# Reordering the value/residual projection on the tensor engine and moving the output epilogue to the next vector step in a hand-synchronised attention pipeline

A Trainium2 kernel in raw Bass, reviewed for correctness before it was run.

## The reference

~~~python
import numpy as np
import jax
import jax.numpy as jnp
def _softmax(x, axis=-1):
    return jax.nn.softmax(x, axis=axis)
def _gelu(x):
    return jax.nn.gelu(x, approximate=True)
def _silu(x):
    return jax.nn.silu(x)
def _sigmoid(x):
    return jax.nn.sigmoid(x)
def _layernorm(x, axis=-1, eps=1e-05):
    m = jnp.mean(x, axis=axis, keepdims=True)
    v = jnp.var(x, axis=axis, keepdims=True)
    return (x - m) / jnp.sqrt(v + eps)
def _scatter_add(tgt, idx, src, axis=0):
    return tgt.at[idx].add(src)
def _segment_sum(src, seg, n):
    return jax.ops.segment_sum(src, seg, n)
kernel_name = 'mk_rec_standalone_d1_rec_r8_585824'
def setup_inputs(seed: int=0):
    np.random.seed(seed)
    _w = jnp.asarray
    def _rec_inputs():
        import jax
        import jax.numpy as jnp
        _rk = jax.random.key(seed)
        r_x = -0.000154596 + 0.999967 * jax.random.normal(jax.random.fold_in(_rk, 1), (2048, 64, 128), jnp.float32)
        return r_x
    r_x = _rec_inputs()
    def _L0_rec_setup():
        import jax, jax.numpy as jnp
        import numpy as np
        B, F, E = (2048, 64, 128)
        ATT_D, HEADS = (32, 4)
        def _split_heads(t):
            b, f, _ = t.shape
            return t.reshape(b, f, HEADS, ATT_D).transpose(2, 0, 1, 3)
        key = jax.random.key(seed)
        k0, k1, k2, k3, k4 = jax.random.split(key, 5)
        return {'x': jax.random.normal(k0, (B, F, E), dtype=jnp.float32), 'W_query': jax.random.normal(k1, (E, ATT_D * HEADS), dtype=jnp.float32) * 0.05, 'W_key': jax.random.normal(k2, (E, ATT_D * HEADS), dtype=jnp.float32) * 0.05, 'W_value': jax.random.normal(k3, (E, ATT_D * HEADS), dtype=jnp.float32) * 0.05, 'W_res': jax.random.normal(k4, (E, ATT_D * HEADS), dtype=jnp.float32) * 0.05}
    _L0_rec_all = _L0_rec_setup()
    _L0_rec_in = {k: v for k, v in _L0_rec_all.items() if k in ('W_query', 'W_key', 'W_value', 'W_res')}
    del _L0_rec_all
    return {'r_x': r_x, 'L0_rec_W_query': _L0_rec_in['W_query'], 'L0_rec_W_key': _L0_rec_in['W_key'], 'L0_rec_W_value': _L0_rec_in['W_value'], 'L0_rec_W_res': _L0_rec_in['W_res']}
def reference(r_x, L0_rec_W_query, L0_rec_W_key, L0_rec_W_value, L0_rec_W_res):
    import jax
    import jax.numpy as jnp
    def _L0_rec_ref(x, W_query, W_key, W_value, W_res):
        import jax, jax.numpy as jnp
        import numpy as np
        B, F, E = (2048, 64, 128)
        ATT_D, HEADS = (32, 4)
        def _split_heads(t):
            b, f, _ = t.shape
            return t.reshape(b, f, HEADS, ATT_D).transpose(2, 0, 1, 3)
        q = _split_heads(jnp.einsum('bfe,ed->bfd', x, W_query))
        k = _split_heads(jnp.einsum('bfe,ed->bfd', x, W_key))
        v = _split_heads(jnp.einsum('bfe,ed->bfd', x, W_value))
        scores = jnp.einsum('hbqd,hbkd->hbqk', q, k)
        attn = jax.nn.softmax(scores, axis=-1)
        out = jnp.einsum('hbqk,hbkd->hbqd', attn, v)
        out = out.transpose(1, 2, 0, 3).reshape(x.shape[0], x.shape[1], HEADS * ATT_D)
        out = out + jnp.einsum('bfe,ed->bfd', x, W_res)
        return jax.nn.relu(out)
    y = _L0_rec_ref(r_x, L0_rec_W_query, L0_rec_W_key, L0_rec_W_value, L0_rec_W_res)
    return y
_drawn_inputs = setup_inputs
def setup_inputs(seed=0):
    import zlib
    import numpy as np
    out = dict(_drawn_inputs(seed))
    spreads = {}
    factors = {}
    for name, (base, spread) in spreads.items():
        noise = np.random.default_rng([zlib.crc32(name.encode()), seed]).standard_normal(out[name].shape)
        drawn = base * np.exp(spread * noise) if base else spread * noise
        out[name] = jnp.asarray(drawn.astype(out[name].dtype))
    for name, factor in factors.items():
        out[name] = (out[name] * factor).astype(out[name].dtype)
    return out
~~~

## The kernel before

This version passed the check below.

~~~python
from contextlib import ExitStack
import concourse.bass as bass
from concourse import mybir
F32 = mybir.dt.float32
F32R = mybir.dt.float32r
ALU = mybir.AluOpType
ACT = mybir.ActivationFunctionType
AX_X = mybir.AxisListType.X
P = 128
HEADS = 4
PAIRS = HEADS // 2
TILES = 2
SEQS = 2
BANK = 512
def attention_program(nc, x, w_query, w_key, w_value, w_res, out):
    B, F, E = x.shape
    D = w_query.shape[1] // HEADS
    COLS = HEADS * D
    assert E == P and COLS == P and F * SEQS == P and D * HEADS == P
    GROUPS = B // (SEQS * TILES)
    assert GROUPS * SEQS * TILES == B and GROUPS % 2 == 0 and GROUPS >= 8
    SCORES = HEADS * F
    VONE = 2 * D + 2
    BLOCKS = TILES * SEQS * PAIRS
    TOK = TILES * P
    x_groups = x.rearrange("(g t s) f e -> g (s f) t e", t=TILES, s=SEQS)
    out_groups = out.rearrange("(g t s) f e -> g (s f) t e", t=TILES, s=SEQS)
    with ExitStack() as ctx:
        def sb(name, shape, dt=F32):
            return ctx.enter_context(nc.sbuf_tensor(name, shape, dt))
        def bank(name):
            return ctx.enter_context(nc.psum_tensor(name, [P, BANK], F32))
        def sem(name):
            return ctx.enter_context(nc.semaphore(name))
        ident = sb("ident", [P, P])
        w_raw = sb("w_raw", [P, 4, COLS])
        w_hi = sb("w_hi", [P, 4, COLS], F32R)
        w_lo = sb("w_lo", [P, 4, COLS], F32R)
        x_in = sb("x_in", [P, 2, TILES, E])
        x_hi = [sb(f"x_hi{i}", [P, TOK], F32R) for i in range(2)]
        x_lo = [sb(f"x_lo{i}", [P, TOK], F32R) for i in range(2)]
        y = sb("y", [P, 2, TILES, COLS])
        q_t = sb("q_t", [P, TOK])
        k_diag = sb("k_diag", [P, TILES * SEQS, HEADS, F])
        v_diag = sb("v_diag", [P, BLOCKS, VONE])
        row_max = sb("row_max", [P, TILES * HEADS])
        shifted = sb("shifted", [P, TILES * SCORES])
        probs = sb("probs", [P, TILES * SCORES])
        probs_t = sb("probs_t", [P, TILES * PAIRS, P])
        inv_sum = sb("inv_sum", [P, TILES * HEADS])
        attn = sb("attn", [P, TILES * COLS])
        ps_x, ps_q, ps_k, ps_s, ps_pt, ps_o = [bank(f"ps_{n}") for n in ("x", "q", "k", "s", "pt", "o")]
        ps_vr = [bank(f"ps_vr{i}") for i in range(2)]
        w_loaded = sem("w_loaded")
        x_loaded = [sem(f"x_loaded{i}") for i in range(2)]
        y_stored = [sem(f"y_stored{i}") for i in range(2)]
        ident_zero, ident_ready = sem("ident_zero"), sem("ident_ready")
        diag_zero, ones_ready = sem("diag_zero"), sem("ones_ready")
        whi_ready, wlo_ready = sem("whi_ready"), sem("wlo_ready")
        xt_done, q_done, k_done, vr_done = sem("xt_done"), sem("q_done"), sem("k_done"), sem("vr_done")
        s_done, pt_done, o_done = sem("s_done"), sem("pt_done"), sem("o_done")
        xhi_ready, xlo_ready = sem("xhi_ready"), sem("xlo_ready")
        q_ready, k_ready = sem("q_ready"), sem("k_ready")
        v_ready = sem("v_ready")
        max_ready, shifted_ready, probs_ready = sem("max_ready"), sem("shifted_ready"), sem("probs_ready")
        pt_ready, inv_ready, attn_ready = sem("pt_ready"), sem("inv_ready"), sem("attn_ready")
        sum_ready, y_ready = sem("sum_ready"), sem("y_ready")
        block = ctx.enter_context(nc.Block())
        def run(engine, step, first):
            for g in range(first, 4):
                step(g, g % 2)
            with engine.Fori(2, GROUPS // 2 - 1) as i:
                for parity in range(2):
                    step(i * 2 + parity, parity)
            for g in range(GROUPS - 2, GROUPS + 2):
                step(g, g % 2)
        def has(g, least=0):
            return not isinstance(g, int) or least <= g < GROUPS
        def dma_count(g, parity):
            return (g - parity) * 8 + 16
        def heads_of(ap):
            return ap.rearrange("p (t w q j d) -> p t w q j d", t=TILES, w=2, q=PAIRS, j=2)
        @block.sync
        def _(sp):
            def load(g, parity):
                sp.dma_start(x_in[:, parity], x_groups[g]).then_inc(x_loaded[parity], 16)
            load(0, 0)
            load(1, 1)
            def step(g, parity):
                if has(g + 2):
                    if has(g, 0):
                        sp.wait_ge(xt_done, g + 1)
                    load(g + 2, parity)
                if has(g - 2):
                    sp.wait_ge(y_ready, g - 1)
                    sp.dma_start(out_groups[g - 2], y[:, parity]).then_inc(y_stored[parity], 16)
            run(sp, step, 0)
            for parity in range(2):
                sp.wait_ge(y_stored[parity], 8 * GROUPS)
        @block.gpsimd
        def _(pool):
            nc.gpsimd.memset(ident[:, :], 0.0).then_inc(ident_zero, 1)
            pool.wait_ge(ident_zero, 1)
            nc.gpsimd.affine_select(out=ident[:, :], in_=ident[:, :], compare_op=ALU.not_equal, fill=1.0, base=0,
                                    pattern=[[-1, P]], channel_multiplier=1).then_inc(ident_ready, 1)
        @block.tensor
        def _(pe):
            def transpose_x(g, parity):
                pe.wait_ge(x_loaded[parity], dma_count(g, parity))
                for t in range(TILES):
                    last = nc.tensor.transpose(ps_x[:, t * P:(t + 1) * P], x_in[:, parity, t, :], ident[:, :])
                last.then_inc(xt_done, 1)
            def project_qk(g, parity):
                pe.wait_ge(xlo_ready, g + 1)
                for w, ps, done in ((0, ps_q, q_done), (1, ps_k, k_done)):
                    nc.tensor.matmul(ps[:, 0:TOK], w_hi[:, w, :], x_hi[parity][:, :], start=True, stop=False)
                    nc.tensor.matmul(ps[:, 0:TOK], w_lo[:, w, :], x_hi[parity][:, :], start=False, stop=False)
                    nc.tensor.matmul(ps[:, 0:TOK], w_hi[:, w, :], x_lo[parity][:, :], start=False,
                                     stop=True).then_inc(done, 1)
            def step(g, parity):
                if has(g):
                    pe.wait_ge(q_ready, g + 1)
                    pe.wait_ge(k_ready, g + 1)
                    if has(g, 1):
                        pe.wait_ge(shifted_ready, g)
                    for t in range(TILES):
                        for s in range(SEQS):
                            last = nc.tensor.matmul(
                                ps_s[s * F:(s + 1) * F, t * SCORES:(t + 1) * SCORES],
                                q_t[:, t * P + s * F:t * P + (s + 1) * F],
                                k_diag[:, t * SEQS + s, :, :].rearrange("p h f -> p (h f)"), start=True, stop=True)
                    last.then_inc(s_done, 1)
                if has(g - 1):
                    pe.wait_ge(probs_ready, g)
                    if has(g - 1, 1):
                        pe.wait_ge(pt_ready, g - 1)
                    for c in range(TILES * PAIRS):
                        last = nc.tensor.transpose(ps_pt[:, c * P:(c + 1) * P], probs[:, c * P:(c + 1) * P],
                                                   ident[:, :])
                    last.then_inc(pt_done, 1)
                if has(g + 1):
                    project_qk(g + 1, 1 - parity)
                if has(g + 2):
                    transpose_x(g + 2, parity)
                if has(g - 1):
                    pe.wait_ge(pt_ready, g)
                    pe.wait_ge(v_ready, g)
                    if has(g - 1, 1):
                        pe.wait_ge(attn_ready, g - 1)
                    for t in range(TILES):
                        for q in range(PAIRS):
                            for s in range(SEQS):
                                c = t * PAIRS + q
                                last = nc.tensor.matmul(
                                    ps_o[s * F:(s + 1) * F, c * VONE:(c + 1) * VONE],
                                    probs_t[:, c, s * F:(s + 1) * F],
                                    v_diag[:, (t * SEQS + s) * PAIRS + q, :], start=True, stop=True)
                    last.then_inc(o_done, 1)
                if has(g):
                    if has(g, 2):
                        pe.wait_ge(sum_ready, g - 1)
                    vr, hi, lo = ps_vr[parity], x_hi[parity], x_lo[parity]
                    w_vr_hi = w_hi[:, 2:4, :].rearrange("p w c -> p (w c)")
                    w_vr_lo = w_lo[:, 2:4, :].rearrange("p w c -> p (w c)")
                    for t in range(TILES):
                        cols, tok = slice(t * 2 * COLS, (t + 1) * 2 * COLS), slice(t * P, (t + 1) * P)
                        nc.tensor.matmul(vr[:, cols], hi[:, tok], w_vr_hi, start=True, stop=False)
                        nc.tensor.matmul(vr[:, cols], hi[:, tok], w_vr_lo, start=False, stop=False)
                        last = nc.tensor.matmul(vr[:, cols], lo[:, tok], w_vr_hi, start=False, stop=True)
                    last.then_inc(vr_done, 1)
            pe.wait_ge(ident_ready, 1)
            transpose_x(0, 0)
            pe.wait_ge(wlo_ready, 1)
            project_qk(0, 0)
            transpose_x(1, 1)
            pe.wait_ge(diag_zero, 1)
            pe.wait_ge(ones_ready, 1)
            run(pe, step, 0)
        @block.scalar
        def _(act):
            def copy_k(g):
                act.wait_ge(k_done, g + 1)
                for h in range(HEADS):
                    rows = slice(h * D, (h + 1) * D)
                    last = nc.scalar.copy(k_diag[rows, :, h, :],
                                          ps_k[rows, 0:TOK].rearrange("p (b f) -> p b f", f=F))
                last.then_inc(k_ready, 1)
            def copy_v(g, parity):
                blocks = v_diag[:, :, :].rearrange("p (t s q) c -> p t s q c", t=TILES, s=SEQS)
                act.wait_ge(vr_done, g + 1)
                for s in range(SEQS):
                    for j in range(2):
                        last = nc.scalar.copy(blocks[j * F:(j + 1) * F, :, s, :, j * D:(j + 1) * D],
                                              heads_of(ps_vr[parity][:, :])[s * F:(s + 1) * F, :, 0, :, j, :])
                last.then_inc(v_ready, 1)
            def copy_xhi(g, parity):
                act.wait_ge(xt_done, g + 1)
                if has(g - 2):
                    act.wait_ge(vr_done, g - 1)
                nc.scalar.copy(x_hi[parity][:, :], ps_x[:, 0:TOK]).then_inc(xhi_ready, 1)
            def step(g, parity):
                if has(g - 1):
                    act.wait_ge(pt_done, g)
                    nc.scalar.copy(probs_t[:, :, :].rearrange("p c q -> p (c q)"), ps_pt[:, :]).then_inc(pt_ready, 1)
                if has(g + 1):
                    copy_k(g + 1)
                if has(g):
                    act.wait_ge(shifted_ready, g + 1)
                    nc.scalar.activation(probs[:, :], shifted[:, :], ACT.Exp).then_inc(probs_ready, 1)
                if has(g + 2):
                    copy_xhi(g + 2, parity)
                if has(g):
                    copy_v(g, parity)
            for n, w in enumerate((w_query, w_key, w_value, w_res)):
                act.dma_start(w_raw[:, n, :], w).then_inc(w_loaded, 16)
            act.wait_ge(w_loaded, 64)
            nc.scalar.copy(w_hi[:, :, :], w_raw[:, :, :]).then_inc(whi_ready, 1)
            copy_xhi(0, 0)
            act.wait_ge(diag_zero, 1)
            copy_k(0)
            copy_xhi(1, 1)
            run(act, step, 0)
        @block.vector
        def _(dve):
            def split_xlo(g, parity):
                dve.wait_ge(xhi_ready, g + 1)
                nc.vector.tensor_tensor(x_lo[parity][:, :], ps_x[:, 0:TOK], x_hi[parity][:, :].bitcast(F32),
                                        ALU.subtract).then_inc(xlo_ready, 1)
            def copy_q(g):
                dve.wait_ge(q_done, g + 1)
                nc.vector.tensor_copy(q_t[:, :], ps_q[:, 0:TOK]).then_inc(q_ready, 1)
            def step(g, parity):
                scores = ps_s[:, :].rearrange("p (h f) -> p h f", f=F)
                if has(g):
                    dve.wait_ge(s_done, g + 1)
                    nc.vector.reduce_max(row_max[:, :], scores, AX_X).then_inc(max_ready, 1)
                if has(g - 2):
                    dve.wait_ge(sum_ready, g - 1)
                    nc.vector.tensor_scalar(y[:, parity], y[:, parity], 0.0, None, ALU.max).then_inc(y_ready, 1)
                if has(g):
                    dve.wait_ge(max_ready, g + 1)
                    if has(g, 1):
                        dve.wait_ge(probs_ready, g)
                    nc.vector.tensor_tensor(shifted[:, :].rearrange("p (h f) -> p h f", f=F), scores,
                                            row_max[:, :].unsqueeze(2).to_broadcast([P, TILES * HEADS, F]),
                                            ALU.subtract).then_inc(shifted_ready, 1)
                if has(g + 1):
                    copy_q(g + 1)
                if has(g - 1):
                    sums = ps_o[:, 0:TILES * PAIRS * VONE].rearrange("p (c w) -> p c w", w=VONE)
                    dve.wait_ge(o_done, g)
                    nc.vector.reciprocal(inv_sum[:, :].rearrange("p (c j) -> p c j", j=2),
                                         sums[:, :, 2 * D:]).then_inc(inv_ready, 1)
                    dve.wait_ge(inv_ready, g)
                    nc.vector.tensor_tensor(
                        attn[:, :].rearrange("p (c j d) -> p c j d", j=2, d=D),
                        sums[:, :, 0:2 * D].rearrange("p c (j d) -> p c j d", j=2),
                        inv_sum[:, :].rearrange("p (c j) -> p c j", j=2).unsqueeze(3)
                        .to_broadcast([P, TILES * PAIRS, 2, D]),
                        ALU.mult).then_inc(attn_ready, 1)
                    dve.wait_ge(attn_ready, g)
                    if has(g - 1, 2):
                        dve.wait_ge(y_stored[1 - parity], dma_count(g - 3, 1 - parity))
                    res = ps_vr[1 - parity][:, :].rearrange("p (t w c) -> p t w c", t=TILES, w=2)[:, :, 1, :]
                    nc.vector.tensor_tensor(y[:, 1 - parity], res,
                                            attn[:, :].rearrange("p (t c) -> p t c", t=TILES),
                                            ALU.add).then_inc(sum_ready, 1)
                if has(g + 2):
                    split_xlo(g + 2, parity)
            nc.vector.memset(k_diag[:, :, :, :], 0.0)
            nc.vector.memset(v_diag[:, :, :], 0.0).then_inc(diag_zero, 1)
            dve.wait_ge(diag_zero, 1)
            nc.vector.memset(v_diag[0:F, :, 2 * D:2 * D + 1], 1.0)
            nc.vector.memset(v_diag[F:P, :, 2 * D + 1:VONE], 1.0).then_inc(ones_ready, 1)
            dve.wait_ge(whi_ready, 1)
            nc.vector.tensor_tensor(w_lo[:, :, :], w_raw[:, :, :], w_hi[:, :, :].bitcast(F32),
                                    ALU.subtract).then_inc(wlo_ready, 1)
            split_xlo(0, 0)
            copy_q(0)
            split_xlo(1, 1)
            run(dve, step, 0)
_INS = ["r_x", "L0_rec_W_query", "L0_rec_W_key", "L0_rec_W_value", "L0_rec_W_res"]
def kernel(**inputs):
    import numpy as _np
    import concourse.bacc as _bacc
    from concourse import mybir as _mybir
    from concourse.bass_utils import run_bass_kernel_spmd as _run
    nc = _bacc.Bacc("TRN2", target_bir_lowering=False, num_devices=1)
    arrays, args = {}, []
    for name in _INS:
        a = _np.ascontiguousarray(inputs[name])
        arrays[f"in_{name}_dram"] = a
        args.append(nc.dram_tensor(f"in_{name}_dram", a.shape, _mybir.dt.from_np(a.dtype), kind="ExternalInput").ap())
    shape = inputs["r_x"].shape
    out = nc.dram_tensor("out_0_dram", shape, _mybir.dt.float32, kind="ExternalOutput").ap()
    attention_program(nc, *args, out)
    r = _run(nc, [arrays], core_ids=[0])
    return r.results[0]["out_0_dram"]
~~~

## The change

The change tightens the software pipeline of a raw-semaphore multi-head attention kernel. The tensor engine now issues the value/residual projection of group `g` before the probability-times-value matmuls of group `g-1`, so it has work while `probs_t` is copied out and the scalar engine gets its projection earlier. The vector engine's normalise-and-add-residual epilogue moves from the end of step `g` to the start of step `g+1`, reindexed from `g-1` to `g-2`. On the vector engine `split_xlo` of step `g` then no longer waits for the output matmuls of the same step.

~~~diff
--- before.py
+++ after.py
@@ -141,8 +141,20 @@
                 if has(g + 1):
                     project_qk(g + 1, 1 - parity)
                 if has(g + 2):
                     transpose_x(g + 2, parity)
+                if has(g):
+                    if has(g, 2):
+                        pe.wait_ge(sum_ready, g - 1)
+                    vr, hi, lo = ps_vr[parity], x_hi[parity], x_lo[parity]
+                    w_vr_hi = w_hi[:, 2:4, :].rearrange("p w c -> p (w c)")
+                    w_vr_lo = w_lo[:, 2:4, :].rearrange("p w c -> p (w c)")
+                    for t in range(TILES):
+                        cols, tok = slice(t * 2 * COLS, (t + 1) * 2 * COLS), slice(t * P, (t + 1) * P)
+                        nc.tensor.matmul(vr[:, cols], hi[:, tok], w_vr_hi, start=True, stop=False)
+                        nc.tensor.matmul(vr[:, cols], hi[:, tok], w_vr_lo, start=False, stop=False)
+                        last = nc.tensor.matmul(vr[:, cols], lo[:, tok], w_vr_hi, start=False, stop=True)
+                    last.then_inc(vr_done, 1)
                 if has(g - 1):
                     pe.wait_ge(pt_ready, g)
                     pe.wait_ge(v_ready, g)
                     if has(g - 1, 1):
@@ -155,20 +167,8 @@
                                     ps_o[s * F:(s + 1) * F, c * VONE:(c + 1) * VONE],
                                     probs_t[:, c, s * F:(s + 1) * F],
                                     v_diag[:, (t * SEQS + s) * PAIRS + q, :], start=True, stop=True)
                     last.then_inc(o_done, 1)
-                if has(g):
-                    if has(g, 2):
-                        pe.wait_ge(sum_ready, g - 1)
-                    vr, hi, lo = ps_vr[parity], x_hi[parity], x_lo[parity]
-                    w_vr_hi = w_hi[:, 2:4, :].rearrange("p w c -> p (w c)")
-                    w_vr_lo = w_lo[:, 2:4, :].rearrange("p w c -> p (w c)")
-                    for t in range(TILES):
-                        cols, tok = slice(t * 2 * COLS, (t + 1) * 2 * COLS), slice(t * P, (t + 1) * P)
-                        nc.tensor.matmul(vr[:, cols], hi[:, tok], w_vr_hi, start=True, stop=False)
-                        nc.tensor.matmul(vr[:, cols], hi[:, tok], w_vr_lo, start=False, stop=False)
-                        last = nc.tensor.matmul(vr[:, cols], lo[:, tok], w_vr_hi, start=False, stop=True)
-                    last.then_inc(vr_done, 1)
             pe.wait_ge(ident_ready, 1)
             transpose_x(0, 0)
             pe.wait_ge(wlo_ready, 1)
             project_qk(0, 0)
@@ -229,8 +229,26 @@
             def copy_q(g):
                 dve.wait_ge(q_done, g + 1)
                 nc.vector.tensor_copy(q_t[:, :], ps_q[:, 0:TOK]).then_inc(q_ready, 1)
             def step(g, parity):
+                if has(g - 2):
+                    sums = ps_o[:, 0:TILES * PAIRS * VONE].rearrange("p (c w) -> p c w", w=VONE)
+                    dve.wait_ge(o_done, g - 1)
+                    nc.vector.reciprocal(inv_sum[:, :].rearrange("p (c j) -> p c j", j=2),
+                                         sums[:, :, 2 * D:]).then_inc(inv_ready, 1)
+                    dve.wait_ge(inv_ready, g - 1)
+                    nc.vector.tensor_tensor(
+                        attn[:, :].rearrange("p (c j d) -> p c j d", j=2, d=D),
+                        sums[:, :, 0:2 * D].rearrange("p c (j d) -> p c j d", j=2),
+                        inv_sum[:, :].rearrange("p (c j) -> p c j", j=2).unsqueeze(3)
+                        .to_broadcast([P, TILES * PAIRS, 2, D]),
+                        ALU.mult).then_inc(attn_ready, 1)
+                    dve.wait_ge(attn_ready, g - 1)
+                    if has(g - 2, 2):
+                        dve.wait_ge(y_stored[parity], dma_count(g - 4, parity))
+                    res = ps_vr[parity][:, :].rearrange("p (t w c) -> p t w c", t=TILES, w=2)[:, :, 1, :]
+                    nc.vector.tensor_tensor(y[:, parity], res, attn[:, :].rearrange("p (t c) -> p t c", t=TILES),
+                                            ALU.add).then_inc(sum_ready, 1)
                 scores = ps_s[:, :].rearrange("p (h f) -> p h f", f=F)
                 if has(g):
                     dve.wait_ge(s_done, g + 1)
                     nc.vector.reduce_max(row_max[:, :], scores, AX_X).then_inc(max_ready, 1)
@@ -245,27 +263,8 @@
                                             row_max[:, :].unsqueeze(2).to_broadcast([P, TILES * HEADS, F]),
                                             ALU.subtract).then_inc(shifted_ready, 1)
                 if has(g + 1):
                     copy_q(g + 1)
-                if has(g - 1):
-                    sums = ps_o[:, 0:TILES * PAIRS * VONE].rearrange("p (c w) -> p c w", w=VONE)
-                    dve.wait_ge(o_done, g)
-                    nc.vector.reciprocal(inv_sum[:, :].rearrange("p (c j) -> p c j", j=2),
-                                         sums[:, :, 2 * D:]).then_inc(inv_ready, 1)
-                    dve.wait_ge(inv_ready, g)
-                    nc.vector.tensor_tensor(
-                        attn[:, :].rearrange("p (c j d) -> p c j d", j=2, d=D),
-                        sums[:, :, 0:2 * D].rearrange("p c (j d) -> p c j d", j=2),
-                        inv_sum[:, :].rearrange("p (c j) -> p c j", j=2).unsqueeze(3)
-                        .to_broadcast([P, TILES * PAIRS, 2, D]),
-                        ALU.mult).then_inc(attn_ready, 1)
-                    dve.wait_ge(attn_ready, g)
-                    if has(g - 1, 2):
-                        dve.wait_ge(y_stored[1 - parity], dma_count(g - 3, 1 - parity))
-                    res = ps_vr[1 - parity][:, :].rearrange("p (t w c) -> p t w c", t=TILES, w=2)[:, :, 1, :]
-                    nc.vector.tensor_tensor(y[:, 1 - parity], res,
-                                            attn[:, :].rearrange("p (t c) -> p t c", t=TILES),
-                                            ALU.add).then_inc(sum_ready, 1)
                 if has(g + 2):
                     split_xlo(g + 2, parity)
             nc.vector.memset(k_diag[:, :, :, :], 0.0)
             nc.vector.memset(v_diag[:, :, :], 0.0).then_inc(diag_zero, 1)
~~~

## The check

The check is the build for the chip, then a run in the instruction-level simulator with its race detector on. The run must end, and the outputs must be finite and agree with the reference within bounds. The ways it can end:

A. it passes
B. a data race: two accesses to the same memory (SBUF, PSUM or DRAM) that nothing orders, a PSUM bank conflict among them
C. a semaphore race: a wait that different increments can meet, or an increment or clear that is not ordered with a wait and can change what the wait sees
D. deadlock or hang: instructions wait on each other for ever, whether the build finds the cycle, the simulator stops, or the run times out
E. NaN or inf turns up in an output or on the way
F. wrong values: finite, but they differ from the reference by more than the check allows
G. a read of memory that was never written or still holds another tile's data, or an access out of bounds
H. the build refuses the kernel: no space, an operand or instruction that the hardware rules do not allow, or a check of the builder such as low-precision accumulation
I. the chip stops the program with an error

## The review, before the run

In the new order, PE step g issues scores(g), the probs transpose(g-1), project_qk(g+1), transpose_x(g+2), vr(g) and o(g-1). DVE step g runs the epilogue(g-2), max(g), relu(g-2), shifted(g), copy_q(g+1) and split_xlo(g+2). ACT and SP are unchanged.

**`v_diag` (least trusted).** This is a single buffer with no parity.
- It is written by `copy_v(g)` on ACT and read by o(g) on PE.
- Read after write holds: o(g-1) has `pe.wait_ge(v_ready, g)`.
- For write after read, `copy_v(g)` must not start before o(g-1) has finished reading. Its only own wait is `act.wait_ge(vr_done, g + 1)`.
- Before the change o(g-1) preceded vr(g) on PE. The Trainium skill's TensorE page says matmuls complete in program order, so `vr_done` also proved that o(g-1) was done.
- Now vr(g) comes first and `vr_done` says nothing about o(g-1).

The other waits ACT passes before `copy_v(g)` do not restore the order:
- `pt_done >= g` is the transpose(g-1), before o(g-1) on PE.
- `k_done >= g+2` is project_qk(g+1), also before it.
- `xt_done >= g+3` is transpose_x(g+2), also before it.
- `shifted_ready >= g+1` comes from DVE step g, whose newest output wait is `dve.wait_ge(o_done, g - 1)`, which covers only o(g-2).

At g=1, PE raises `vr_done` to 2 and then starts the eight matmuls of o(0) reading `v_diag`. ACT sees `vr_done >= 2`, runs `copy_xhi(3)`, then writes group 1's values into the same `v_diag` rows and columns. No semaphore path connects the two. The same holds in every later step up to g = GROUPS-1. If the write lands early, group g-1 is multiplied by group g's values. A wait on `o_done >= g` in `copy_v` for g >= 1 would restore the order without a cycle.

**`ps_vr[parity]`.** vr(g) waits `sum_ready >= g-1`, so the residual read of g-2 is done. `copy_v(g-2)` is covered by the `v_ready >= g-1` wait before o(g-2). The ACT and DVE reads of one bank are ordered, since epilogue(g) waits for o(g), which waits for `copy_v(g)`. Safe.

**`ps_o`, `inv_sum`, `attn`.** o(g-1) waits `attn_ready >= g-1`. Reciprocal, multiply and add are separated by waits on `inv_ready` and `attn_ready`. The add of g-3 is finished before `attn` is rewritten, because step g-1's relu waits `sum_ready >= g-2`. Safe.

**`y`.** The new `y_stored[parity]` wait uses `dma_count(g - 4, parity)`, which at g=4 is 16, the first store on that parity. The relu waits for the sum, and the store waits for `y_ready`. Safe.

**`x_hi`, `x_lo`, `ps_x`.** `copy_xhi(g+2)` still waits for vr(g). `split_xlo(g+2)` follows `xhi_ready`. transpose_x(g+2) follows the `xlo_ready` wait of project_qk(g+1). Safe.

**`q_t`, `k_diag`, `ps_s`, `shifted`, `probs`, `probs_t`.** Their orders are untouched. In particular `copy_k(g+1)` follows project_qk(g+1), which follows scores(g). `probs_t` is rewritten by the copy in ACT step g, after transpose(g-1), which follows o(g-2) on PE. Safe.

**Deadlock.** vr(g) needs sum(g-2) at the top of DVE step g. That needs o(g-2) from PE step g-1, which needs attn(g-3) from DVE step g-1. Each of these edges goes backward in steps or to the epilogue at the start of the same DVE step, which waits on other engines only for earlier steps. No cycle.

**Counts and tail.** The epilogue runs for g-2 = 0..GROUPS-1, the last at step GROUPS+1, so `sum_ready`, `attn_ready`, `inv_ready` and `y_ready` each reach GROUPS. SP's final wait is unchanged.

**Shapes, dtypes, initialisation.** The moved expressions are the same, with parity renamed consistently. The memsets of `v_diag` still precede PE's use. Numerics are unchanged apart from the possible overwrite.

Chances: A 4, B 88, C 1, D 2, E 0.5, F 3.5, G 0.5, H 0.5, I 0.
Forecast: B

## The result

The version failed with a data race.

~~~text
RaceCondition: Single-core race (core 0)
WRITE(v_diag) without proper synchronization with prior op READ(v_diag) which is PE instruction #51, but this WRITE is only synchronized with PE instructions through #50.
Prior Instruction I-197 :  PE Matmult wait:S[v_ready]>=1 out=[dt.float32@ps_o_set:[[512, 64], [1, 66]]] in=[dt.float32@v_diag_set:[[528, 128], [1, 66]], dt.float32@probs_t_set:[[512, 128], [1, 64]]] start_tensor_calc=True stop_tensor_calc=True tile_size=(128, 64) tile_position=(0, 0) 
Current Instruction I-522 : ACT TensorCopy wait:S[vr_done]>=2 out=[dt.float32@v_diag_set:[[528, 64], [264, 2], [66, 2], [1, 32]]] in=[dt.float32@ps_vr1_set:[[512, 64], [256, 2], [64, 2], [1, 32]]] 
~~~

## The repair

A later version passed the same check. Against the failing version:

~~~diff
--- before.py
+++ after.py
@@ -40,9 +40,9 @@
         x_hi = [sb(f"x_hi{i}", [P, TOK], F32R) for i in range(2)]
         x_lo = [sb(f"x_lo{i}", [P, TOK], F32R) for i in range(2)]
         y = sb("y", [P, 2, TILES, COLS])
+        v_diag = [sb(f"v_diag{i}", [P, BLOCKS, VONE]) for i in range(2)]
         q_t = sb("q_t", [P, TOK])
         k_diag = sb("k_diag", [P, TILES * SEQS, HEADS, F])
-        v_diag = sb("v_diag", [P, BLOCKS, VONE])
         row_max = sb("row_max", [P, TILES * HEADS])
         shifted = sb("shifted", [P, TILES * SCORES])
         probs = sb("probs", [P, TILES * SCORES])
@@ -166,7 +166,7 @@
                                 last = nc.tensor.matmul(
                                     ps_o[s * F:(s + 1) * F, c * VONE:(c + 1) * VONE],
                                     probs_t[:, c, s * F:(s + 1) * F],
-                                    v_diag[:, (t * SEQS + s) * PAIRS + q, :], start=True, stop=True)
+                                    v_diag[1 - parity][:, (t * SEQS + s) * PAIRS + q, :], start=True, stop=True)
                     last.then_inc(o_done, 1)
             pe.wait_ge(ident_ready, 1)
             transpose_x(0, 0)
@@ -186,7 +186,7 @@
                                           ps_k[rows, 0:TOK].rearrange("p (b f) -> p b f", f=F))
                 last.then_inc(k_ready, 1)
             def copy_v(g, parity):
-                blocks = v_diag[:, :, :].rearrange("p (t s q) c -> p t s q c", t=TILES, s=SEQS)
+                blocks = v_diag[parity][:, :, :].rearrange("p (t s q) c -> p t s q c", t=TILES, s=SEQS)
                 act.wait_ge(vr_done, g + 1)
                 for s in range(SEQS):
                     for j in range(2):
@@ -267,10 +267,13 @@
                 if has(g + 2):
                     split_xlo(g + 2, parity)
             nc.vector.memset(k_diag[:, :, :, :], 0.0)
-            nc.vector.memset(v_diag[:, :, :], 0.0).then_inc(diag_zero, 1)
+            nc.vector.memset(v_diag[0][:, :, :], 0.0)
+            nc.vector.memset(v_diag[1][:, :, :], 0.0).then_inc(diag_zero, 1)
             dve.wait_ge(diag_zero, 1)
-            nc.vector.memset(v_diag[0:F, :, 2 * D:2 * D + 1], 1.0)
-            nc.vector.memset(v_diag[F:P, :, 2 * D + 1:VONE], 1.0).then_inc(ones_ready, 1)
+            for ones in v_diag:
+                nc.vector.memset(ones[0:F, :, 2 * D:2 * D + 1], 1.0)
+                last = nc.vector.memset(ones[F:P, :, 2 * D + 1:VONE], 1.0)
+            last.then_inc(ones_ready, 1)
             dve.wait_ge(whi_ready, 1)
             nc.vector.tensor_tensor(w_lo[:, :, :], w_raw[:, :, :], w_hi[:, :, :].bitcast(F32),
                                     ALU.subtract).then_inc(wlo_ready, 1)
~~~

## Which parts matter

Each of these was run through the same check:

- only the part of the repair at lines 169 to 169 (from `v_diag[:, (t * SEQS + s) * PAIRS + q, :], start=True, stop=True)`) of the failing version: was refused by the build ("IndexError: too many indices for AP: access pattern is 2-dimensional, but 3 were indexed /   line 106, in attention_program: @block.tensor /   line 178, in _: run(pe, step, 0)")
- only the part of the repair at lines 189 to 189 (from `blocks = v_diag[:, :, :].rearrange("p (t s q) c -> p t s q c", t=TILES`) of the failing version: was refused by the build ("IndexError: too many indices for AP: access pattern is 2-dimensional, but 3 were indexed /   line 222, in _: run(act, step, 0) /   line 71, in run: step(g, g % 2)")
- only the part of the repair at lines 270 to 273 (from `nc.vector.memset(v_diag[:, :, :], 0.0).then_inc(diag_zero, 1)`) of the failing version: was refused by the build ("IndexError: too many indices for AP: access pattern is 2-dimensional, but 3 were indexed /   line 298, in kernel: attention_program(nc, *args, out) /   line 223, in attention_program: @block.vector")
- the repair without its part at lines 43 to 45 (from `q_t = sb("q_t", [P, TOK])`) of the failing version: was refused by the build ("IndexError: too many indices for AP: access pattern is 2-dimensional, but 3 were indexed /   line 106, in attention_program: @block.tensor /   line 178, in _: run(pe, step, 0)")

## Why

`v_diag` is one SBUF tensor reused by every group. ACT's `copy_v(g)` fills it and PE's o(g-1) reads it. `copy_v` has one wait of its own, `act.wait_ge(vr_done, g + 1)`.

Before the change, each PE step issued o(g-1) and after it the value/residual matmuls vr(g). Matmuls complete in program order, so `vr_done` also told ACT that o(g-1) had read `v_diag`. The change moved vr(g) ahead of o(g-1) and left `copy_v` alone. The guard against overwriting a buffer still being read was only a side effect of that order.

The tool's numbers agree with a count of the PE matmuls and transposes:

- The lead-in issues 2 transposes, 6 projections and 2 transposes, which makes 10.
- Step 0 issues 4 score matmuls, 6 projections, 2 transposes and 6 vr matmuls, which brings the count to 28.
- Step 1 issues 4 score matmuls, 4 transposes of `probs`, 6 projections, 2 transposes and the 6 matmuls of vr(1), which brings it to 50.
- Number 51 is the first matmul of o(0). It carries `wait:S[v_ready]>=1` and reads `v_diag`.

The last matmul of vr(1), #50, raises `vr_done` to 2. The reported write waits on `S[vr_done]>=2` and reads `ps_vr1`, so it is the first copy of `copy_v(1)`. It is ordered after #50 and not after #51, which is the message: "only synchronized with PE instructions through #50".

No other wait on ACT closes the gap. `pt_done`, `k_done` and `xt_done` are posted by PE work ahead of o(g-1). `shifted_ready >= g+1` reaches back only to `dve.wait_ge(o_done, g - 1)`, which covers o(g-2).

The repair makes `v_diag` a list of two tensors. `copy_v(g)` writes `v_diag[parity]` and o(g-1) reads `v_diag[1 - parity]`. The previous reader of the tensor that `copy_v(g)` writes is now o(g-2). It is issued in PE step g-1, ahead of vr(g), so `vr_done >= g+1` proves it finished. For example, `copy_v(2)` waits for 3, posted by vr(2) in step 2, after o(0) in step 1. This removes the conflict; it does not merely silence the checker. Reads after writes keep their order through `pe.wait_ge(v_ready, g)`.

The memset lines are needed because the second tensor must also hold its zero off-diagonal blocks and its ones columns. By the code, nothing else writes them. A version with the list and without these initialisations was not run.

The runs of parts do not separate the lines by effect. All four were refused with the same IndexError, because in each `v_diag` is a single tensor where some use indexes it as a list. They show only that the changed uses need the list declaration.

By the code, the moved DVE epilogue has no part in the fault. The repair leaves it as it is and passes. The old place (not run with the new PE order) would not have helped either: there `shifted` of step g is issued before the epilogue that waits for `o_done >= g`.

A smaller repair would be `act.wait_ge(o_done, g)` in `copy_v` for g >= 1 (not run). By the code it closes no cycle, since o(g-1) needs only earlier ACT work, but it puts ACT behind o(g-1) again.

The evidence does not settle whether the simulated output would have been wrong. It also does not settle whether later trips would be reported, though the same code applies to them.

## On a chip

It could do harm: ACT could put group g's values into `v_diag` while PE still reads it for group g-1, giving finite but wrong outputs with no semaphore to stop it. The Trainium skill's architecture overview calls unsynchronised concurrent access to the same memory by independent engines a real hazard. Whether the write would land early enough depends on timing, since `copy_xhi(g+2)`, for all but the last two groups, runs on ACT between the signal and the write, and nothing shown measures that.

## The review in hindsight

The review named the fault and chose the right letter. The deciding step was to ask what `vr_done` had proved before the move: "Now vr(g) comes first and `vr_done` says nothing about o(g-1)." It then went through the other semaphores that ACT's step waits on, `pt_done`, `k_done`, `xt_done` and `shifted_ready`, and showed that each reaches back only to PE work before o(g-1). That turned a missing direct wait into a real absence of order.

The trip it worked out, g=1 with `vr_done` at 2 and the reads of o(0), is the pair that the tool reports. Its proposed `o_done` wait differs from the repair that passed, which gives `v_diag` a second buffer; the wait itself was not run. No step of the review is contradicted by the result.

## What to carry to other kernels

When instructions are moved within one engine of a hand-synchronised kernel, list every semaphore the moved ones raise and ask what else its waiters took it to prove. A signal may have covered earlier reads on the same engine only through program order, and moving the signal ahead of those reads removes that cover. If the producer of a single buffer may now run before the last reader has finished, that order must be restored, for example by a wait on the reader. A second copy, which is what passed here with both copies initialised, moves the requirement to the reader of two groups back, so check that some wait of the producer still proves that reader done; here `vr_done` does.
